# A change to a kernel

A Trainium2 kernel in raw Bass. Each change is traced through the code before it is run; then its result is given, and at the end why.

## The inputs

From the reference program:

~~~python
kernel_name = 'mk_hybrid_d1_jaxref_r8_817ec0'
~~~

The reference program's inputs, by name, type and shape:

~~~text
L0_attn_a_data: float32 [2, 512, 512]
L0_attn_a_mask: int32 [512, 512]
L0_attn_a_weight: float32 [512, 512]
L0_attn_a_bias: float32 [512]
L0_attn_b_in_proj_w: float32 [18560, 512]
L0_attn_b_conv_w: float32 [10240, 1, 4]
L0_attn_b_conv_b: float32 [10240]
L0_attn_b_dt_bias: float32 [128]
L0_attn_b_A_log: float32 [128]
L0_attn_b_D: float32 [128]
L0_attn_b_norm_w: float32 [8192]
L0_attn_b_out_proj_w: float32 [512, 8192]
L0_ffn_gate_w: int32 [512, 1792]
L0_ffn_gate_z: int32 [4, 1792]
L0_ffn_gate_s: float32 [4, 1792]
L0_ffn_up_w: int32 [512, 1792]
L0_ffn_up_z: int32 [4, 1792]
L0_ffn_up_s: float32 [4, 1792]
L0_ffn_down_w: int32 [1792, 512]
L0_ffn_down_z: int32 [14, 512]
L0_ffn_down_s: float32 [14, 512]
~~~

## The kernel

This version passes the check below. Parts that the changes do not touch are left out, as marked.

~~~python
from contextlib import ExitStack
import concourse.bass as bass
from concourse import mybir
P = 128
F32 = mybir.dt.float32
F32R = mybir.dt.float32r
BF16 = mybir.dt.bfloat16
I32 = mybir.dt.int32
ALU = mybir.AluOpType
ACT = mybir.ActivationFunctionType
AX_X = mybir.AxisListType.X
B, S, D = 2, 512, 512
T = B * S // P
KT = D // P
LN_EPS = 1e-5
BLK = 32
I = 1792
IT = I // P
PAIRS = IT // 2
GU = 2 * KT * P
H, HD, NS, CS = 128, 64, 128, 128
G = 8
INNER = H * HD
# ... lines 24 to 26 left out
CPB = S // CS
HG = H // G
PAD = TAPS - 1
QG = HG // 2
PAIR = 2 * HD
JP = INNER // PAIR
K = B * JP
OFFC = CPB - 1
HALF = 4
TPS = CPB // HALF
PASSES = ((0, 0), (0, 1), (1, 0))
def build(nc, x_in, mask_t, wa_t, bias_a, w_in, conv_w, conv_b, dt_bias, a_log, d_res, norm_w, w_out,
          gu_w, gu_z, gu_s, dn_w, dn_z, dn_s, x_mid, e_t, a_parts, out):
    with ExitStack() as ctx:
        def sem(name):
            return ctx.enter_context(nc.semaphore(name))
        def scope():
            inner = ExitStack()
            def sb(name, shape, dt=F32):
                return inner.enter_context(nc.sbuf_tensor(name, shape, dt))
            return inner, sb
        def banks(name):
            inner = ExitStack()
            return inner, [inner.enter_context(nc.psum_tensor(f"{name}{i}", [P, 512], F32)) for i in range(8)]
        banks_ctx, bank = banks("bank")
        ident = ctx.enter_context(nc.sbuf_tensor("ident", [P, P], F32))
        tri = ctx.enter_context(nc.sbuf_tensor("tri", [P, P], F32))
        ones = ctx.enter_context(nc.sbuf_tensor("ones", [P, P], F32))
# ... lines 55 to 72 stand in the diff
                    feed(t)
                nc.vector.bn_stats(n.stats[:, t], n.x[:, t]).then_inc(n.stats_done, 1)
            dve.wait_ge(n.stats_done, 6 * i + 2)
            for t in (2 * i, 2 * i + 1):
                nc.vector.bn_aggr(n.mv[:, t], n.stats[:, t]).then_inc(n.stats_done, 1)
            dve.wait_ge(n.stats_done, 6 * i + 4)
            nc.vector.tensor_scalar(n.rstd[:, 2 * i:2 * i + 2], n.mv[:, 2 * i:2 * i + 2, 1], LN_EPS, None, ALU.add)\
                .then_inc(n.stats_done, 1)
        def norm_root(act, n, i):
            act.wait_ge(n.stats_done, 6 * i + 5)
            nc.scalar.activation(n.rstd[:, 2 * i:2 * i + 2], n.rstd[:, 2 * i:2 * i + 2], ACT.Sqrt)\
                .then_inc(n.std_done, 1)
# ... lines 85 to 90 stand in the diff
                wait.wait_ge(n.turned, t - 1)
            api.tensor_scalar(n.xn[:, t % 2], n.x[:, t], n.mv[:, t, 0:1], n.rstd[:, t:t + 1],
                              ALU.subtract, ALU.mult).then_inc(n.xn_done, 1)
        def norm_turn(pe, n, t):
            pe.wait_ge(n.xn_done, t + 1)
# ... lines 96 to 131 stand in the diff
                self.dn_f = sb(name + "_dn_f", [P, D])
                self.dn = sb(name + "_dn", [P, 2, 2, D], F32R)
# ... lines 134 to 138 left out
            def load_gu(self, sp, p, j):
                def row(a):
                    return a[bass.ds(2 * p + j, 1)]
                sp.dma_start(self.gu_q[j][:], row(gu_w).rearrange("o p c -> p (o c)")).then_inc(self.gu_loaded[j], 16)
                sp.dma_start(self.gu_zr[j][:], row(gu_z).to_broadcast([P, GU])).then_inc(self.gu_loaded[j], 16)
                sp.dma_start(self.gu_sr[j][:], row(gu_s).to_broadcast([P, GU])).then_inc(self.gu_loaded[j], 16)
            def load_dn(self, sp, p, j):
                def row(a):
                    return a[bass.ds(2 * p + j, 1)]
                sp.dma_start(self.dn_q[:, j], row(dn_w).rearrange("o p c -> p (o c)")).then_inc(self.dn_loaded[j], 16)
                sp.dma_start(self.dn_zr[:, j], row(dn_z).to_broadcast([P, D])).then_inc(self.dn_loaded[j], 16)
                sp.dma_start(self.dn_sr[:, j], row(dn_s).to_broadcast([P, D])).then_inc(self.dn_loaded[j], 16)
        def ffn(name, tiles, dst, lead, also_load=None, also_after=None):
            xr, n, lnt = tiles.xr, tiles.n, tiles.lnt
            gu_q, gu_zr, gu_sr, gu_f, gu = tiles.gu_q, tiles.gu_zr, tiles.gu_sr, tiles.gu_f, tiles.gu
# ... lines 154 to 159 left out
            dn_hi, dn_lo = sem(name + "_dn_hi"), sem(name + "_dn_lo")
# ... lines 161 to 167 stand in the diff
                    body(p, False)
                body(PAIRS - 1, True)
            with nc.Block() as block:
                @block.sync
                def _(sp):
# ... lines 173 to 187 left out
                    def deq_gu(p, j):
                        dve.wait_ge(gu_loaded[j], 48 * p + 48)
                        nc.vector.tensor_tensor(gu_q[j][:].bitcast(F32), gu_q[j][:], gu_zr[j][:], ALU.subtract)\
                            .then_inc(gu_sub, 1)
                        dve.wait_ge(gu_sub, 2 * p + (j + 1))
                        if not (isinstance(p, int) and p == 0 and j == 0):
                            dve.wait_ge(gu_lo, 2 * p + j)
                        nc.vector.tensor_tensor(gu_f[:], gu_q[j][:].bitcast(F32), gu_sr[j][:], ALU.mult)\
                            .then_inc(gu_deq, 1)
# ... lines 197 to 258 left out
                    def high_gu(p, j):
                        act.wait_ge(gu_deq, 2 * p + (j + 1))
                        if not (isinstance(p, int) and p == 0):
                            act.wait_ge(u_mm, 4 * p + (2 * j - 2))
                        nc.scalar.activation(gu[:, j, 0], gu_f[:], ACT.Copy).then_inc(gu_hi, 1)
# ... lines 264 to 294 left out
                def _(pe):
                    def body(p, last, first=False):
# ... lines 297 to 315 left out
                        for t in range(T):
# ... lines 317 to 320 left out
                            for i, (j, (a, b)) in enumerate((j, ab) for j in range(2) for ab in PASSES):
                                mm = nc.tensor.matmul(dn_bank[t % 4][:], h[:, j, a, t * P:(t + 1) * P], dn[:, j, b],
# ... lines 323 to 327 left out
                        body(p, False)
# ... lines 329 to 335 stand in the diff
        bias_sb = sb("bias_sb", [P, D])
        rowsum = sb("rowsum", [P, KT * (D // BLK)])
        block_on = sb("block_on", [P, KT * (D // BLK)])
        scope_a.close()
        early, sb = scope()
# ... lines 341 to 348 stand in the diff
        w_sb = sb("w_sb", [P, WR, 2, KT * P], F32R)
        m_w, m_stats_done = sem("m_weights_loaded"), sem("m_stats_done")
        w_loaded = [sem(f"w_loaded{j}") for j in range(NR)]
        def load_early(sp):
# ... lines 353 to 355 left out
            sp.dma_start(d_col[:], d_res).then_inc(m_w, 16)
            sp.dma_start(dtb_col[:], dt_bias.rearrange("o h -> h o")).then_inc(m_w, 16)
            sp.dma_start(wdt_raw[:], w_in[DT_T]).then_inc(m_w, 16)
            sp.dma_start(w_raw[:, 0], w_in[B_T]).then_inc(w_loaded[0], 16)
# ... lines 360 to 366 stand in the diff
        class Mixing:
# ... lines 368 to 371 left out
            mm, biased, res = sem("a_mm"), sem("a_biased"), sem("a_res")
            NB = D // BLK
            def sync(self, sp, tiles):
                x_tiles = x_in.rearrange("(t p) d -> p t d", p=P)
                sp.dma_start(mask_sb[:], mask_t).then_inc(self.mask_loaded, 16)
                sp.dma_start(xr[:, 0:4], x_tiles[:, 0:4]).then_inc(self.loaded[0], 16)
                sp.dma_start(wa_raw[:], wa_t).then_inc(self.w_loaded, 16)
                sp.dma_start(xr[:, 4:8], x_tiles[:, 4:8]).then_inc(self.loaded[1], 16)
                sp.dma_start(bias_sb[:], bias_a.to_broadcast([P, D])).then_inc(self.biased_in, 16)
                for j in range(2):
                    tiles.load_gu(sp, 0, j)
                    tiles.load_dn(sp, 0, j)
# ... lines 384 to 451 left out
                def feed(t):
                    dve.wait_ge(self.mm, t + 1)
                    dve.wait_ge(self.biased, t + 1)
                    nc.vector.tensor_tensor(xr[:, t], xr[:, t], bank[t % 4][:], ALU.add).then_inc(self.res, 1)
                    dve.wait_ge(self.res, t + 1)
# ... lines 457 to 526 left out
            def tensor_between(self, pe, n):
                norm_turn(pe, n, 6)
                norm_turn(pe, n, 7)
                pe.wait_ge(self.res, T)
# ... lines 531 to 533 left out
        acc = xr
        scope_s, sb = scope()
        lnt = sb("m_lnt", [P, 2, KT, T * P], F32R)
# ... lines 537 to 540 left out
        psum = ExitStack()
        RING = [psum.enter_context(nc.psum_tensor(f"ring{i}", [P, 512], F32)) for i in range(3)]
        ARG = psum.enter_context(nc.psum_tensor("arg", [P, 2, S], F32))
        XT = psum.enter_context(nc.psum_tensor("xt", [P, S], F32))
        ST = psum.enter_context(nc.psum_tensor("st", [P, S], F32))
        YT = psum.enter_context(nc.psum_tensor("yt", [P, S], F32))
# ... lines 547 to 561 left out
        m_rstd = sbp("m_rstd", [P, T])
# ... lines 563 to 576 left out
        scope_p.close()
        wo_raw = sb("wo_raw", [P, 2, D])
        wo = sb("wo", [P, WOR, 2, D], F32R)
# ... lines 580 to 595 stand in the diff
        scratch_stored = sem("scratch_stored")
# ... lines 597 to 601 left out
        prj_mm, tap_done, conv_part, conv_done = sem("prj_mm"), sem("tap_done"), sem("conv_part"), sem("conv_done")
        silu_x, silu_z, silu_bc = sem("silu_x"), sem("silu_z"), sem("silu_bc")
        gram_mm, btok_mm, gt_done, btok_done = sem("gram_mm"), sem("btok_mm"), sem("gt_done"), sem("btok_done")
        arg_mm, arg_clamped, exp_done, em_done = sem("arg_mm"), sem("arg_clamped"), sem("exp_done"), sem("em_done")
        xt_mm, xdt_done, xdec_done = sem("xt_mm"), sem("xdt_done"), sem("xdec_done")
        st_mm, st_part, st_done, ce_done = sem("st_mm"), sem("st_part"), sem("st_done"), sem("ce_done")
        yt_mm, y_done, y2_done, ysq_done = sem("yt_mm"), sem("y_done"), sem("y2_done"), sem("ysq_done")
        yg_done, yg_hi, yg_lo = sem("yg_done"), sem("yg_hi"), sem("yg_lo")
        out_mm, acc_done = sem("out_mm"), sem("acc_done")
        NG = K // QG
        def need(eng, s, n):
            if n > 0:
                eng.wait_ge(s, n)
# ... lines 615 to 630 left out
        UNIT = {}
        CONVED = {}
        RINGED = {}
# ... lines 634 to 640 left out
        def gram_in(k):
            if k < 0:
                return [0]
            n, q = k // QG + 1, k % QG
            return [n] if q == 5 and n < NG else []
        STEPS = K + 1 + HALF
        for k in range(-1, STEPS):
# ... lines 648 to 653 left out
            grams = [("gram", 0), ("btok", 0)] if k < 0 else []
# ... lines 655 to 660 stand in the diff
            return XT if n else ring_bank(("gram", n))
        def btok_bank(n):
            return ST if n else ring_bank(("btok", n))
# ... lines 664 to 668 left out
        def unit_batch(unit):
            kind, i = unit
# ... lines 671 to 679 stand in the diff
                        if u < NR:
# ... lines 681 to 711 left out
                for k in range(K + 1):
                    load_units(k + 1)
                    if k + 1 < K:
# ... lines 715 to 725 stand in the diff
                        return
                    kind, i = RING_AT[at]
# ... lines 728 to 825 left out
                def project_out(i, t):
                    dst = ring_bank(("out", (i, t)))
                    ring_free(("out", (i, t)))
                    pe.wait_ge(yg_lo, HALF * (i + 1))
                    pe.wait_ge(wo_lo, HALF * (i + 1))
                    for m, (j, (yp, wp)) in enumerate((j, ab) for j in range(HALF * i, HALF * (i + 1))
                                                      for ab in PASSES):
# ... lines 833 to 838 stand in the diff
                        pe.wait_ge(m_lo, t - 5)
                    for k in range(KT):
                        mm = nc.tensor.transpose(LN_BANK[t][:, k * P:(k + 1) * P], m_xn[:, t % 4, k * P:(k + 1) * P],
                                                 ident[:])
                    mm.then_inc(m_turned, 1)
                def project_dt(b):
                    pe.wait_ge(m_lo, 4 * b + 4)
                    pe.wait_ge(wdt_lo, 1)
                    for i, (k, (wp, xp)) in enumerate((k, ab) for k in range(KT) for ab in PASSES):
                        mm = nc.tensor.matmul(ARG[:, b], wdt[:, wp, k * P:(k + 1) * P], lnt[:, xp, k, b * S:(b + 1) * S],
# ... lines 849 to 855 stand in the diff
                            mm = nc.tensor.transpose((XT, ST)[b][:, c * H:(c + 1) * H], dt_h[:, at:at + CS], ident[:])
                        mm.then_inc(dtt_mm, 1)
                def cumulate():
                    for b in range(B):
                        pe.wait_ge(adt_done, b + 1)
                        for c in range(CPB):
                            mm = nc.tensor.matmul(ARG[:, b, c * CS:(c + 1) * CS], a_dt[:, b, c * H:(c + 1) * H], tri[:],
# ... lines 863 to 897 left out
                for k in range(STEPS):
                    if 0 < k < K - 1:
                        project(("x", k + 1))
                    if 1 <= k <= K:
                        outputs(k - 1)
# ... lines 903 to 922 stand in the diff
                    need(act, prj_mm, u - WR + 1)
# ... lines 924 to 947 left out
                def copy_btok(n):
                    act.wait_ge(btok_mm, n + 1)
                    need(act, st_mm, QG * (n - 1))
                    nc.scalar.activation(b_tok[:, n % 2], btok_bank(n)[:, 0:OFFC * NS], ACT.Copy)\
                        .then_inc(btok_done, 1)
# ... lines 953 to 961 left out
                def y_high(k):
                    act.wait_ge(yg_done, k + 1)
                    if k >= OR:
                        act.wait_ge(out_mm, CPB * ((k - OR) // HALF + 1))
                    nc.scalar.activation(ygs[:, k % OR, 0], sz[:, k % 3], ACT.Copy).then_inc(yg_hi, 1)
                def wo_high(j):
                    act.wait_ge(wo_loaded[j % 2], 16 * (j // 2 + 1))
# ... lines 969 to 985 stand in the diff
                nc.scalar.activation(a_neg[:], a_neg[:], ACT.Exp).then_inc(softplus, 1)
# ... lines 987 to 993 stand in the diff
                tap(("c", 0))
                w_high(("x", 1))
                tap(("x", 0))
                for b in range(B):
                    act.wait_ge(cum_mm, b + 1)
                    nc.scalar.activation(cum[:, b * CPB:(b + 1) * CPB].rearrange("p c l -> p (c l)"), ARG[:, b], ACT.Copy)                        .then_inc(cum_done, 1)
# ... lines 1000 to 1011 stand in the diff
# ... lines 1012 to 1014 left out
                copy_btok(0)
                for b in range(B):
# ... lines 1017 to 1023 stand in the diff
                    for j in wo_of(k):
                        wo_high(j)
                    if 0 < k < K - 1:
                        tap(("x", k + 1))
                    for unit in ahead[1:2]:
# ... lines 1029 to 1036 stand in the diff
                    if k + 1 < K:
# ... lines 1038 to 1041 left out
                    for unit in bc_units(k):
# ... lines 1043 to 1050 stand in the diff
                    dst = xc[:, i % 3] if kind == "x" else bc[:, i % 2, "bc".index(kind)]
                    src = ring_bank(unit)
# ... lines 1053 to 1061 left out
                def mask_gram(n):
                    dve.wait_ge(gram_mm, n + 1)
                    nc.vector.tensor_tensor(
                        gt[:, n % 2].rearrange("p (c l) -> p c l", l=CS),
                        gram_bank(n)[:].rearrange("p (c l) -> p c l", l=CS),
                        tri[:].rearrange("p (o l) -> p o l", o=1).to_broadcast([P, CPB, CS]),
                        ALU.mult).then_inc(gt_done, 1)
# ... lines 1069 to 1131 left out
                def accumulate(i, t):
                    at = batch(HALF * i) * CPB + t
                    dve.wait_ge(out_mm, CPB * i + t + 1)
                    if i > 0:
                        dve.wait_ge(acc_done, CPB * (i - 1) + t + 1)
                    if HALF * i % JP == 0:
                        nc.vector.tensor_copy(acc[:, at], ring_bank(("out", (i, t)))[:]).then_inc(acc_done, 1)
# ... lines 1139 to 1145 stand in the diff
                                            lnt[:, 0, :, t * P:(t + 1) * P].bitcast(F32), ALU.subtract).then_inc(m_lo, 1)
                dve.wait_ge(m_stats_done, T)
                for t in range(T):
# ... lines 1149 to 1155 stand in the diff
                    if t >= 4:
                        dve.wait_ge(m_turned, t - 3)
# ... lines 1158 to 1166 stand in the diff
                        .then_inc(pre_done, 1)
                dve.wait_ge(pre_done, B)
# ... lines 1169 to 1177 stand in the diff
                        out=a_dt[:, b].rearrange("p (c h) -> p c h", h=H),
                        in0=(XT, ST)[b][:].rearrange("p (c h) -> p c h", h=H), scalar=-1.0,
                        in1=a_neg[:].rearrange("p (o h) -> p o h", o=1).to_broadcast([P, CPB, H]),
                        op0=ALU.mult, op1=ALU.mult).then_inc(adt_done, 1)
                for b in range(B):
                    nc.vector.tensor_copy(dt_q[:, b * JP:(b + 1) * JP],
                                          (XT, ST)[b][:].rearrange("p (c j h) -> p j c h", c=CPB, h=2)).then_inc(adt_done, 1)
# ... lines 1185 to 1207 stand in the diff
                        conv(("x", k + 1))
                    if k < K:
                        scale_x(k)
                    if 1 <= k <= K:
# ... lines 1212 to 1224 stand in the diff
                    nc.gpsimd.tensor_tensor(w_sb[:, u % WR, 1], w_raw[:, u % NR], w_sb[:, u % WR, 0].bitcast(F32),
                                            ALU.subtract).then_inc(w_lo, 1)
# ... lines 1227 to 1230 left out
                def sum_squares(k):
                    part = ysq[:, batch(k) * S:(batch(k) + 1) * S]
# ... lines 1233 to 1245 left out
                nc.gpsimd.tensor_tensor(wdt[:, 1], wdt_raw[:], wdt[:, 0].bitcast(F32), ALU.subtract).then_inc(wdt_lo, 1)
                w_low(("b", 0))
                w_low(("c", 0))
                w_low(("x", 0))
# ... lines 1250 to 1256 stand in the diff
                pool.wait_ge(cum_exp, 2)
                nc.gpsimd.tensor_tensor(dec_h[:], diff[:].rearrange("p c l -> p (c l)"), dt_h[:], ALU.mult)\
                    .then_inc(dec_done, 1)
                w_low(("z", 1))
                for k in range(STEPS):
# ... lines 1262 to 1268 left out
                    if 1 <= k <= K:
# ... lines 1270 to 1337 stand in the diff
def kernel(**inputs):
# ... lines 1339 to 1343 left out
    def tiles(a, n):
# ... lines 1345 to 1375 left out
    x_mid = nc.dram_tensor("x_mid", (B * S, D), F32, kind="Internal").ap()
# ... lines 1377 to 1382 left out
~~~

## The check

Each version is built for the chip and then run in the instruction-level simulator with its race detector on. The run must end, and the outputs must be finite and agree with the reference within bounds. A version can fail by a data race, a semaphore race, a deadlock, NaN or inf, wrong values, a read of memory that it has not written, or a refusal by the build. The simulator fills memory that was never written with NaN and refuses most reads of bytes that still belong to an earlier tile.

## Change 1, to the kernel above

~~~diff
--- before.py
+++ after.py
@@ -55,18 +55,19 @@
         consts_zero = sem("consts_zero")
         consts_ready = sem("consts_ready")
         class Norm:
-            def __init__(self, name, sb, x):
-                self.x, self.lnt = x, None
+            def __init__(self, name, sb, x, banks):
+                self.x, self.lnt, self.xn, self.banks = x, None, None, banks
                 self.stats = sb(name + "_stats", [P, T, 6])
                 self.mv = sb(name + "_mv", [P, T, 2])
                 self.rstd = sb(name + "_rstd", [P, T])
-                self.xn = sb(name + "_xn", [P, 2, D])
+                self.shift = sb(name + "_shift", [P, T])
                 self.stats_done = sem(name + "_stats_done")
                 self.std_done = sem(name + "_std_done")
                 self.xn_done = sem(name + "_xn_done")
                 self.turned = sem(name + "_turned")
                 self.hi_done = sem(name + "_hi_done")
                 self.lo_done = sem(name + "_lo_done")
+                self.shift_done = sem(name + "_shift_done") if banks is None else None
         def norm_stats(dve, n, i, feed=None):
             for t in (2 * i, 2 * i + 1):
                 if feed:
@@ -85,6 +86,17 @@
         def norm_inverse(dve, n, i):
             dve.wait_ge(n.std_done, i + 1)
             nc.vector.reciprocal(n.rstd[:, 2 * i:2 * i + 2], n.rstd[:, 2 * i:2 * i + 2]).then_inc(n.stats_done, 1)
+        def norm_shift(dve, n, i):
+            dve.wait_ge(n.stats_done, 6 * i + 6)
+            nc.vector.scalar_tensor_tensor(out=n.shift[:, 2 * i:2 * i + 2], in0=n.mv[:, 2 * i:2 * i + 2, 0], scalar=-1.0,
+                                           in1=n.rstd[:, 2 * i:2 * i + 2], op0=ALU.mult, op1=ALU.mult)\
+                .then_inc(n.shift_done, 1)
+        def norm_center_act(act, n, t):
+            act.wait_ge(n.shift_done, t // 2 + 1)
+            if t >= 2:
+                act.wait_ge(n.turned, t - 1)
+            nc.scalar.activation(n.xn[:, t % 2], n.x[:, t], ACT.Identity, bias=n.shift[:, t:t + 1],
+                                 scale=n.rstd[:, t:t + 1]).then_inc(n.xn_done, 1)
         def norm_center(wait, api, n, t):
             wait.wait_ge(n.stats_done, 6 * (t // 2) + 6)
             if t >= 2:
@@ -96,36 +108,46 @@
             if t >= 4:
                 pe.wait_ge(n.lo_done, t - 3)
             for k in range(KT):
-                last = nc.tensor.transpose(bank[4 + t % 4][:, k * P:(k + 1) * P],
+                last = nc.tensor.transpose(n.banks[t % 4][:, k * P:(k + 1) * P],
                                            n.xn[:, t % 2, k * P:(k + 1) * P], ident[:])
             last.then_inc(n.turned, 1)
         def norm_high(act, n, t):
             act.wait_ge(n.turned, t + 1)
             nc.scalar.activation(n.lnt[:, 0, :, t * P:(t + 1) * P],
-                                 bank[4 + t % 4][:].rearrange("p (k c) -> p k c", k=KT),
+                                 n.banks[t % 4][:].rearrange("p (k c) -> p k c", k=KT),
                                  ACT.Copy).then_inc(n.hi_done, 1)
         def norm_low(dve, n, t):
             dve.wait_ge(n.hi_done, t + 1)
             nc.vector.tensor_tensor(n.lnt[:, 1, :, t * P:(t + 1) * P],
-                                    bank[4 + t % 4][:].rearrange("p (k c) -> p k c", k=KT),
+                                    n.banks[t % 4][:].rearrange("p (k c) -> p k c", k=KT),
                                     n.lnt[:, 0, :, t * P:(t + 1) * P].bitcast(F32),
                                     ALU.subtract).then_inc(n.lo_done, 1)
         x_sb_ctx = ExitStack()
         xr = x_sb_ctx.enter_context(nc.sbuf_tensor("xr", [P, T, D], F32))
         ysq = x_sb_ctx.enter_context(nc.sbuf_tensor("ysq", [P, B * S], F32))
         eps_row = x_sb_ctx.enter_context(nc.sbuf_tensor("eps_row", [P, T], F32))
+        x_row = x_sb_ctx.enter_context(nc.sbuf_tensor("x_row", [P, D], F32))
+        def sb_x(name, shape, dt=F32):
+            return x_sb_ctx.enter_context(nc.sbuf_tensor(name, shape, dt))
+        n2 = Norm("n2", sb_x, xr, None)
+        nw = sb_x("nw", [P, JP])
+        d_col = sb_x("d_col", [P, JP])
         class FfnTiles:
-            def __init__(self, name, xr, with_residual):
+            def __init__(self, name, xr, banks, norm=None):
                 self.scope, sb = scope()
-                self.xr = xr
-                self.n = Norm(name + "_n", sb, xr)
-                self.gu_q = [sb(f"{name}_gu_q{j}", [P, GU], I32) for j in range(2)]
-                self.gu_zr = [sb(f"{name}_gu_zr{j}", [P, GU], I32) for j in range(2)]
-                self.gu_sr = [sb(f"{name}_gu_sr{j}", [P, GU]) for j in range(2)]
-                self.x_end = sb(name + "_x_end", [P, T, D]) if with_residual else None
+                self.xr, self.banks = xr, banks
+                self.n = norm or Norm(name + "_n", sb, xr, banks[4:8])
+                self.gu_q = [sb(name + "_gu_q0", [P, GU], I32)]
+                self.gu_zr = [sb(name + "_gu_zr0", [P, GU], I32)]
+                self.gu_sr = [sb(name + "_gu_sr0", [P, GU])]
+                self.gu_f = sb(name + "_gu_f", [P, GU])
+                self.x_end = sb(name + "_x_end", [P, CPB, D]) if norm else None
+                self.n.xn = sb(name + "_xn", [P, 2, D])
                 self.n.lnt = self.lnt = sb(name + "_lnt", [P, 2, KT, T * P], F32R)
-                self.gu_f = sb(name + "_gu_f", [P, GU])
                 self.gu = sb(name + "_gu", [P, 2, 2, GU], F32R)
+                self.gu_q.append(sb(name + "_gu_q1", [P, GU], I32))
+                self.gu_zr.append(sb(name + "_gu_zr1", [P, GU], I32))
+                self.gu_sr.append(sb(name + "_gu_sr1", [P, GU]))
                 self.dn_q = sb(name + "_dn_q", [P, 2, D], I32)
                 self.dn_zr = sb(name + "_dn_zr", [P, 2, D], I32)
                 self.dn_sr = sb(name + "_dn_sr", [P, 2, D])
@@ -161,7 +183,7 @@
             g_mm, u_mm, silu_done = sem(name + "_g_mm"), sem(name + "_u_mm"), sem(name + "_silu_done")
             hf_done, h_hi, h_lo = sem(name + "_hf_done"), sem(name + "_h_hi"), sem(name + "_h_lo")
             dn_mm, res_done, stored = sem(name + "_dn_mm"), sem(name + "_res_done"), sem(name + "_stored")
-            g_bank, u_bank, dn_bank = bank[0:2], bank[2:4], bank[4:8]
+            g_bank, u_bank, dn_bank = tiles.banks[0:2], tiles.banks[2:4], tiles.banks[4:8]
             TOK = T * P // 2
             def loops(eng, body):
                 with eng.Fori(0, PAIRS - 1) as p:
@@ -329,7 +351,8 @@
                     body(PAIRS - 1, True)
         NR, WR, WOR, OR = 2, 4, 2 * HALF - 1, 2 * HALF
         scope_a, sb = scope()
-        na = Norm("na", sb, xr)
+        na = Norm("na", sb, xr, bank[4:8])
+        na.xn = sb("na_xn", [P, 2, D])
         blocks = sb("blocks", [P, P])
         mask_sb = sb("mask_sb", [P, KT, D], I32)
         wa_raw = sb("wa_raw", [P, KT, D])
@@ -341,8 +364,6 @@
         wdt_raw = sb("wdt_raw", [P, KT * P])
         cw = sb("cw", [P, CONV // P, TAPS])
         cb = sb("cb", [P, CONV // P])
-        nw = sb("nw", [P, JP])
-        d_col = sb("d_col", [P, JP])
         dtb_col = sb("dtb_col", [P, 1])
         m_stats = sb("m_stats", [P, T, 6])
         w_raw = sb("w_raw", [P, NR, KT * P])
@@ -360,7 +381,7 @@
             sp.dma_start(w_raw[:, 1], w_in[C_T]).then_inc(w_loaded[1], 16)
         def mixer_stats(t):
             nc.vector.bn_stats(m_stats[:, t], xr[:, t]).then_inc(m_stats_done, 1)
-        f1 = FfnTiles("f1", xr, False)
+        f1 = FfnTiles("f1", xr, bank)
         na.lnt = f1.lnt
         scope_w, sb = scope()
         wa = sb("wa", [P, 2, KT, D], F32R)
@@ -580,16 +601,13 @@
         ygs = sb("ygs", [P, OR, 2, S], F32R)
         scope_s.close()
         early.close()
-        f2 = FfnTiles("f2", acc, True)
-        e_x = sem("e_x_loaded")
         LN_BANK = [XT, ST, YT] + RING + [XT, ST]
-        m_root = sem("m_root")
         m_xn_done, m_turned, m_hi, m_lo = sem("m_xn_done"), sem("m_turned"), sem("m_hi"), sem("m_lo")
         a_in, wdt_hi, wdt_lo = sem("a_log_loaded"), sem("wdt_hi"), sem("wdt_lo")
         dt_mm, pre_done = sem("dt_mm"), sem("pre_done")
-        softplus, dt_done, dtt_mm = sem("softplus"), sem("dt_done"), sem("dtt_mm")
+        softplus, dtt_mm = sem("softplus"), sem("dtt_mm")
         adt_done, cum_mm, cum_done = sem("adt_done"), sem("cum_mm"), sem("cum_done")
-        diff_done, cum_exp, dec_done = sem("diff_done"), sem("cum_exp"), sem("dec_done")
+        cum_exp, dec_done = sem("cum_exp"), sem("dec_done")
         dect_mm, decq_done = sem("dect_mm"), sem("decq_done")
         diag_done, last_mm, last_done = sem("diag_done"), sem("last_mm"), sem("last_done")
         parts_done, rest_done = sem("parts_done"), sem("rest_done")
@@ -655,6 +673,15 @@
             for banked in made[:first] + grams + made[first:] + [("out", it) for it in out_tiles(k)]:
                 RINGED[banked] = len(RINGED)
         RING_AT = sorted(RINGED, key=RINGED.get)
+        psum.close()
+        banks_ctx, bank_e = banks("bank_e")
+        last = RINGED["out", (K // HALF - 1, CPB - 1)] % 3
+        n2.banks = bank_e[4:8]
+        f2 = FfnTiles("f2", acc, [bank_e[i] for i in ((last + 1) % 3, last, (last + 2) % 3, 3, 4, 5, 6, 7)], n2)
+        e_x, x_row_in = sem("e_x_loaded"), sem("x_row_in")
+        ssq_mm, mean_done, root_done = sem("ssq_mm"), sem("mean_done"), sem("root_done")
+        factor_done, end_done = sem("factor_done"), sem("end_done")
+        SUM_AT, END_AT, END_STEP = JP + 6, JP + 12, 6
         def ring_bank(banked):
             return RING[RINGED[banked] % 3]
         def gram_bank(n):
@@ -671,9 +698,8 @@
             return i // G if kind in "bc" else batch(i)
         def wo_of(k):
             return [k - 2] if 2 <= k <= K + 1 else []
-        with nc.Block() as block:
-            @block.sync
-            def _(sp):
+        class Mixer:
+            def sync(self, sp, tiles):
                 def load_units(k):
                     for unit in units_of(k):
                         u = UNIT[unit]
@@ -715,11 +741,18 @@
                         load_args(k + 1)
                     if k >= 1:
                         load_out(k - 1)
+                    for t in range(CPB):
+                        if k == END_AT - 4 + END_STEP * t:
+                            need(sp, end_done, t)
+                            sp.dma_start(x_row[:], x_mid[t * P:(t + 1) * P, :]).then_inc(x_row_in, 16)
                 sp.wait_ge(prj_mm, NU)
-                f2.load_gu(sp, 0, 0)
-                sp.dma_start(f2.x_end[:], x_mid.rearrange("(t p) d -> p t d", p=P)).then_inc(e_x, 16)
-            @block.tensor
-            def _(pe):
+                tiles.load_gu(sp, 0, 0)
+                sp.dma_start(tiles.x_end[:], x_mid.rearrange("(t p) d -> p t d", p=P)[:, CPB:T]).then_inc(e_x, 16)
+                sp.wait_ge(yg_lo, K)
+                tiles.load_gu(sp, 0, 1)
+                for j in range(2):
+                    tiles.load_dn(sp, 0, j)
+            def tensor(self, pe, n):
                 def ring_free(banked):
                     at = RINGED[banked] - 3
                     if at < 0:
@@ -833,6 +866,18 @@
                         mm = nc.tensor.matmul(dst[:], ygs[:, j % OR, yp, t * P:(t + 1) * P], wo[:, j % WOR, wp],
                                               start=(m == 0), stop=(m == 3 * HALF - 1))
                     mm.then_inc(out_mm, 1)
+                def square_sums(b):
+                    pe.wait_ge(ysq_done, JP * (b + 1))
+                    if b == 0:
+                        pe.wait_ge(st_done, SUM_AT)
+                        dst = ST[:, OFFC * PAIR:OFFC * PAIR + CPB]
+                    else:
+                        pe.wait_ge(em_done, K)
+                        dst = ARG[:, 0, 0:CPB]
+                    for t in range(CPB):
+                        at = b * S + t * P
+                        mm = nc.tensor.matmul(dst[:, t:t + 1], ysq[:, at:at + P], ones[:, 0:1], start=True, stop=True)
+                    mm.then_inc(ssq_mm, 1)
                 def turn_norm(t):
                     pe.wait_ge(m_xn_done, t + 1)
                     if t >= 6:
@@ -849,7 +894,7 @@
                                               start=(i == 0), stop=(i == 3 * KT - 1))
                     mm.then_inc(dt_mm, 1)
                 def turn_dt():
-                    pe.wait_ge(dt_done, 1)
+                    pe.wait_ge(pre_done, B + 2)
                     for b in range(B):
                         for c in range(CPB):
                             at = b * S + c * CS
@@ -903,20 +948,40 @@
                     if k < K:
                         arguments(k)
                         turn_x(k)
-                    for n in gram_in(k):
-                        turn_b(n)
+                    for g in gram_in(k):
+                        turn_b(g)
                     if k + 1 < K:
                         project(("z", k + 1))
                     for unit in bc_units(k):
                         project(unit)
                     for i, t in out_tiles(k):
                         project_out(i, t)
-                    for n in gram_in(k):
-                        gram(n)
+                    for g in gram_in(k):
+                        gram(g)
+                    if k == SUM_AT:
+                        square_sums(0)
                     if k < K:
                         states(k)
-            @block.scalar
-            def _(act):
+                    if k == K + 1:
+                        pe.wait_ge(em_done, K)
+                        norm_turn(pe, n, 0)
+                        pe.wait_ge(xdt_done, K)
+                        norm_turn(pe, n, 1)
+                        square_sums(1)
+                    if k == K + 2:
+                        pe.wait_ge(st_done, K)
+                        norm_turn(pe, n, 2)
+                        pe.wait_ge(y_done, K)
+                        norm_turn(pe, n, 3)
+                norm_turn(pe, n, 4)
+                norm_turn(pe, n, 5)
+                pe.wait_ge(mean_done, B)
+                pe.wait_ge(acc_done, CPB * (K // HALF) - 1)
+            def tensor_between(self, pe, n):
+                norm_turn(pe, n, 6)
+                norm_turn(pe, n, 7)
+                pe.wait_ge(acc_done, CPB * (K // HALF))
+            def scalar(self, act, n, high_gu):
                 def w_high(unit):
                     u = UNIT[unit]
                     act.wait_ge(w_loaded[u % NR], 16 * (u // NR + 1))
@@ -969,17 +1034,17 @@
                     if j >= WOR:
                         act.wait_ge(out_mm, CPB * ((j - WOR) // HALF + 1))
                     nc.scalar.activation(wo[:, j % WOR, 0], wo_raw[:, j % 2], ACT.Copy).then_inc(wo_hi, 1)
-                def norm_high(t):
+                def mixer_norm_high(t):
                     act.wait_ge(m_turned, t + 1)
                     nc.scalar.activation(lnt[:, 0, :, t * P:(t + 1) * P],
                                          LN_BANK[t][:].rearrange("p (k c) -> p k c", k=KT), ACT.Copy).then_inc(m_hi, 1)
                 act.wait_ge(m_w, 96)
                 nc.scalar.activation(wdt[:, 0], wdt_raw[:], ACT.Copy).then_inc(wdt_hi, 1)
                 act.wait_ge(m_stats_done, 2 * T + 1)
-                nc.scalar.activation(m_rstd[:], m_rstd[:], ACT.Sqrt).then_inc(m_root, 1)
+                nc.scalar.activation(m_rstd[:], m_rstd[:], ACT.Sqrt).then_inc(softplus, 1)
                 w_high(("b", 0))
                 for t in range(T):
-                    norm_high(t)
+                    mixer_norm_high(t)
                     if t == 1:
                         w_high(("c", 0))
                 act.wait_ge(a_in, 16)
@@ -987,7 +1052,7 @@
                 w_high(("x", 0))
                 act.wait_ge(pre_done, B + 1)
                 nc.scalar.activation(low[:], low[:], ACT.Exp).then_inc(softplus, 1)
-                act.wait_ge(softplus, 2)
+                act.wait_ge(softplus, 3)
                 nc.scalar.activation(low[:], low[:], ACT.Ln, bias=1.0).then_inc(softplus, 1)
                 tap(("b", 0))
                 w_high(("z", 0))
@@ -1000,12 +1065,12 @@
                 act.wait_ge(cum_done, B)
                 nc.scalar.activation(parts[:, 0], cum[:].rearrange("p c l -> p (c l)"), ACT.Copy).then_inc(parts_done, 1)
                 nc.scalar.activation(e_end[:], cum[:, :, CS - 1], ACT.Exp).then_inc(cum_exp, 1)
-                act.wait_ge(diff_done, 1)
+                act.wait_ge(rest_done, 1)
                 nc.scalar.activation(diff[:], diff[:], ACT.Exp).then_inc(cum_exp, 1)
-                act.wait_ge(rest_done, 1)
+                act.wait_ge(rest_done, 2)
                 nc.scalar.activation(parts[:, 1], rest[:], ACT.Copy).then_inc(parts_done, 1)
                 nc.scalar.activation(e_cum[:], cum[:].rearrange("p c l -> p (c l)"), ACT.Exp).then_inc(cum_exp, 1)
-                act.wait_ge(rest_done, 2)
+                act.wait_ge(rest_done, 3)
                 nc.scalar.activation(parts[:, 2], rest[:], ACT.Copy).then_inc(parts_done, 1)
                 tap(("x", 1))
                 w_high(("z", 1))
@@ -1017,7 +1082,16 @@
                     act.wait_ge(last_mm, b + 1)
                     nc.scalar.activation(e_last[:, b * CPB:(b + 1) * CPB].rearrange("p c h -> p (c h)"), (ST, YT)[b][:],
                                          ACT.Copy).then_inc(last_done, 1)
+                def factor_root(b):
+                    act.wait_ge(mean_done, b + 1)
+                    part = eps_row[:, b * CPB:(b + 1) * CPB]
+                    nc.scalar.activation(part, part, ACT.Sqrt).then_inc(root_done, 1)
                 for k in range(STEPS):
+                    if k == SUM_AT + 2:
+                        factor_root(0)
+                    for i in range(2):
+                        if k == END_AT + (2 * i + 1) * END_STEP + 2:
+                            norm_root(act, n, i)
                     ahead = units_of(k + 1)
                     for unit in ahead[0:1]:
                         w_high(unit)
@@ -1029,8 +1103,8 @@
                         w_high(unit)
                     if k < K:
                         exponent(k)
-                    for n in gram_in(k):
-                        copy_btok(n)
+                    for g in gram_in(k):
+                        copy_btok(g)
                     if 1 <= k <= K:
                         y_high(k - 1)
                         square(k - 1)
@@ -1043,8 +1117,26 @@
                         tap(unit)
                         if unit[0] == "c":
                             activate_bc(unit[1])
-            @block.vector
-            def _(dve):
+                    if k == K:
+                        high_gu(0, 0)
+                        norm_center_act(act, n, 0)
+                        norm_center_act(act, n, 1)
+                    if k == K + 1:
+                        norm_high(act, n, 0)
+                        norm_center_act(act, n, 2)
+                        norm_high(act, n, 1)
+                        norm_center_act(act, n, 3)
+                        factor_root(1)
+                        norm_high(act, n, 2)
+                        norm_high(act, n, 3)
+                for i in range(2, 4):
+                    norm_root(act, n, i)
+                    norm_center_act(act, n, 2 * i)
+                    norm_center_act(act, n, 2 * i + 1)
+                    norm_high(act, n, 2 * i)
+                    norm_high(act, n, 2 * i + 1)
+                high_gu(0, 1)
+            def vector(self, dve, n, deq_gu):
                 def conv(unit):
                     kind, i = unit
                     v, tile = CONVED[unit], w_tile(unit) - X_T
@@ -1139,7 +1231,7 @@
                     else:
                         nc.vector.tensor_tensor(acc[:, at], acc[:, at], ring_bank(("out", (i, t)))[:], ALU.add)\
                             .then_inc(acc_done, 1)
-                def norm_low(t):
+                def mixer_norm_low(t):
                     dve.wait_ge(m_hi, t + 1)
                     nc.vector.tensor_tensor(lnt[:, 1, :, t * P:(t + 1) * P],
                                             LN_BANK[t][:].rearrange("p (k c) -> p k c", k=KT),
@@ -1149,7 +1241,7 @@
                     nc.vector.bn_aggr(m_mv[:, t], m_stats[:, t]).then_inc(m_stats_done, 1)
                 dve.wait_ge(m_stats_done, 2 * T)
                 nc.vector.tensor_scalar(m_rstd[:], m_mv[:, :, 1], LN_EPS, None, ALU.add).then_inc(m_stats_done, 1)
-                dve.wait_ge(m_root, 1)
+                dve.wait_ge(softplus, 1)
                 nc.vector.reciprocal(m_rstd[:], m_rstd[:]).then_inc(m_stats_done, 1)
                 dve.wait_ge(m_stats_done, 2 * T + 2)
                 for t in range(T):
@@ -1158,9 +1250,9 @@
                     nc.vector.tensor_scalar(m_xn[:, t % 4], xr[:, t], m_mv[:, t, 0:1], m_rstd[:, t:t + 1],
                                             ALU.subtract, ALU.mult).then_inc(m_xn_done, 1)
                     if t >= 2:
-                        norm_low(t - 2)
-                norm_low(T - 2)
-                norm_low(T - 1)
+                        mixer_norm_low(t - 2)
+                mixer_norm_low(T - 2)
+                mixer_norm_low(T - 1)
                 for b in range(B):
                     dve.wait_ge(dt_mm, b + 1)
                     nc.vector.tensor_scalar(pre[:, b * S:(b + 1) * S], ARG[:, b], dtb_col[:], None, ALU.add)\
@@ -1169,9 +1261,9 @@
                 nc.vector.scalar_tensor_tensor(out=low[:], in0=pre[:], scalar=-1.0, in1=pre[:], op0=ALU.mult,
                                                op1=ALU.min).then_inc(pre_done, 1)
                 conv(("b", 0))
-                dve.wait_ge(softplus, 3)
+                dve.wait_ge(softplus, 4)
                 nc.vector.scalar_tensor_tensor(out=dt_h[:], in0=pre[:], scalar=0.0, in1=low[:], op0=ALU.max,
-                                               op1=ALU.add).then_inc(dt_done, 1)
+                                               op1=ALU.add).then_inc(pre_done, 1)
                 for b in range(B):
                     dve.wait_ge(dtt_mm, b + 1)
                     nc.vector.scalar_tensor_tensor(
@@ -1185,23 +1277,82 @@
                 conv(("c", 0))
                 dve.wait_ge(cum_done, B)
                 nc.vector.tensor_tensor(diff[:], cum[:, :, CS - 1:CS].to_broadcast([P, T, CS]), cum[:],
-                                        ALU.subtract).then_inc(diff_done, 1)
+                                        ALU.subtract).then_inc(rest_done, 1)
                 conv(("x", 0))
                 dve.wait_ge(parts_done, 1)
                 nc.vector.tensor_tensor(rest[:], cum[:].rearrange("p c l -> p (c l)"), parts[:, 0], ALU.subtract)                    .then_inc(rest_done, 1)
                 dve.wait_ge(parts_done, 2)
-                dve.wait_ge(rest_done, 1)
+                dve.wait_ge(rest_done, 2)
                 nc.vector.tensor_tensor(rest[:], rest[:], parts[:, 1], ALU.subtract).then_inc(rest_done, 1)
                 mask_gram(0)
                 for b in range(B):
                     dve.wait_ge(dect_mm, b + 1)
                     nc.vector.tensor_copy(dec_q[:, b * JP:(b + 1) * JP],
                                           XT[:].rearrange("p (c j h) -> p j c h", c=CPB, h=2)).then_inc(decq_done, 1)
+                def factor_mean(b):
+                    dve.wait_ge(ssq_mm, b + 1)
+                    if b == 0:
+                        dve.wait_ge(st_mm, SUM_AT + 1)
+                    src = ARG[:, 0, 0:CPB] if b else ST[:, OFFC * PAIR:OFFC * PAIR + CPB]
+                    nc.vector.tensor_scalar(eps_row[:, b * CPB:(b + 1) * CPB], src, 1.0 / INNER, LN_EPS,
+                                            ALU.mult, ALU.add).then_inc(mean_done, 1)
+                def factor(b):
+                    dve.wait_ge(root_done, b + 1)
+                    part = eps_row[:, b * CPB:(b + 1) * CPB]
+                    nc.vector.reciprocal(part, part).then_inc(factor_done, 1)
+                def end_tile(t):
+                    b = t // CPB
+                    dve.wait_ge(acc_done, CPB * (JP // HALF * (b + 1) - 1) + t % CPB + 1)
+                    dve.wait_ge(factor_done, b + 1)
+                    if b:
+                        dve.wait_ge(e_x, 16)
+                        x = f2.x_end[:, t - CPB]
+                    else:
+                        dve.wait_ge(x_row_in, 16 * (t + 1))
+                        x = x_row[:]
+                    nc.vector.scalar_tensor_tensor(out=acc[:, t], in0=acc[:, t], scalar=eps_row[:, t:t + 1], in1=x,
+                                                   op0=ALU.mult, op1=ALU.add).then_inc(end_done, 1)
+                    dve.wait_ge(end_done, t + 1)
+                    nc.vector.bn_stats(n.stats[:, t], acc[:, t]).then_inc(n.stats_done, 1)
+                def end_pair(i):
+                    dve.wait_ge(n.stats_done, 6 * i + 2)
+                    for t in (2 * i, 2 * i + 1):
+                        nc.vector.bn_aggr(n.mv[:, t], n.stats[:, t]).then_inc(n.stats_done, 1)
+                    dve.wait_ge(n.stats_done, 6 * i + 4)
+                    nc.vector.tensor_scalar(n.rstd[:, 2 * i:2 * i + 2], n.mv[:, 2 * i:2 * i + 2, 1], LN_EPS, None, ALU.add)\
+                        .then_inc(n.stats_done, 1)
                 for k in range(STEPS + 1):
+                    if k == SUM_AT + 3:
+                        factor(0)
+                    for t in range(CPB):
+                        if k == END_AT + END_STEP * t:
+                            end_tile(t)
+                            if t % 2:
+                                end_pair(t // 2)
+                    for i in range(2):
+                        if k == END_AT + (2 * i + 1) * END_STEP + 4:
+                            norm_inverse(dve, n, i)
+                            norm_shift(dve, n, i)
+                    if k == K + 2:
+                        factor_mean(1)
                     if 2 <= k <= K + 1:
                         y_low(k - 2)
                     for i, t in out_tiles(k - 1):
                         accumulate(i, t)
+                    if k == K + 1:
+                        norm_low(dve, n, 0)
+                        norm_low(dve, n, 1)
+                    if k == K + 2:
+                        factor(1)
+                        norm_low(dve, n, 2)
+                    if k > K + 1:
+                        end_tile(CPB + k - K - 2)
+                    if k == K + 2:
+                        norm_low(dve, n, 3)
+                    if k == K + 3:
+                        end_pair(2)
+                        norm_inverse(dve, n, 2)
+                        norm_shift(dve, n, 2)
                     if k < K:
                         decay_c(k)
                     if k + 1 < K:
@@ -1212,13 +1363,24 @@
                         gate(k - 1)
                     if k < K:
                         mask_em(k)
+                        if k == SUM_AT:
+                            factor_mean(0)
                         carry(k)
-                    for n in gram_in(k):
-                        mask_gram(n)
+                    for g in gram_in(k):
+                        mask_gram(g)
                     for unit in bc_units(k):
                         conv(unit)
-            @block.gpsimd
-            def _(pool):
+                    if k == K:
+                        deq_gu(0, 0)
+                end_pair(3)
+                norm_low(dve, n, 4)
+                norm_low(dve, n, 5)
+                norm_inverse(dve, n, 3)
+                norm_shift(dve, n, 3)
+                norm_low(dve, n, 6)
+                norm_low(dve, n, 7)
+                deq_gu(0, 1)
+            def gpsimd(self, pool, n, low_gu):
                 def w_low(unit):
                     u = UNIT[unit]
                     pool.wait_ge(w_hi, u + 1)
@@ -1250,7 +1412,7 @@
                 w_low(("z", 0))
                 w_low(("x", 1))
                 pool.wait_ge(cum_exp, 1)
-                pool.wait_ge(dt_done, 1)
+                pool.wait_ge(pre_done, B + 2)
                 nc.gpsimd.tensor_tensor(pre[:].rearrange("p (c h) -> p c h", h=H), ident[:].rearrange("p (o h) -> p o h", o=1).to_broadcast([P, T, H]),
                                         e_end[:].rearrange("p (c o) -> p c o", o=1).to_broadcast([P, T, H]),
                                         ALU.mult).then_inc(diag_done, 1)
@@ -1270,68 +1432,9 @@
                         sum_squares(k - 1)
                     for unit in ahead[2:]:
                         w_low(unit)
-        psum.close()
-        banks_ctx, bank = banks("bank_e")
-        class Ending:
-            ssq_mm, mean_done, root_done = sem("ssq_mm"), sem("mean_done"), sem("root_done")
-            factor_done, done = sem("factor_done"), sem("e_done")
-            def sync(self, sp, tiles):
-                tiles.load_gu(sp, 0, 1)
-                for j in range(2):
-                    tiles.load_dn(sp, 0, j)
-            def gpsimd(self, pool, n, low_gu):
-                for t in range(4):
-                    norm_center(pool, nc.gpsimd, n, t)
                 low_gu(0, 0)
-                for t in range(4, T):
-                    norm_center(pool, nc.gpsimd, n, t)
                 low_gu(0, 1)
-            def vector(self, dve, n, deq_gu):
-                dve.wait_ge(self.ssq_mm, 1)
-                nc.vector.tensor_scalar(eps_row[:], bank[0][:, 0:T], 1.0 / INNER, LN_EPS, ALU.mult, ALU.add)\
-                    .then_inc(self.mean_done, 1)
-                deq_gu(0, 0)
-                dve.wait_ge(self.root_done, 1)
-                nc.vector.reciprocal(eps_row[:], eps_row[:]).then_inc(self.factor_done, 1)
-                dve.wait_ge(self.factor_done, 1)
-                dve.wait_ge(e_x, 16)
-                def feed(t):
-                    nc.vector.scalar_tensor_tensor(out=acc[:, t], in0=acc[:, t], scalar=eps_row[:, t:t + 1],
-                                                   in1=f2.x_end[:, t], op0=ALU.mult, op1=ALU.add).then_inc(self.done, 1)
-                    dve.wait_ge(self.done, t + 1)
-                for i in range(T // 2):
-                    norm_stats(dve, n, i, feed)
-                    norm_inverse(dve, n, i)
-                    if i > 0:
-                        norm_low(dve, n, 2 * i - 2)
-                        norm_low(dve, n, 2 * i - 1)
-                norm_low(dve, n, T - 2)
-                norm_low(dve, n, T - 1)
-                deq_gu(0, 1)
-            def scalar(self, act, n, high_gu):
-                act.wait_ge(self.mean_done, 1)
-                nc.scalar.activation(eps_row[:], eps_row[:], ACT.Sqrt).then_inc(self.root_done, 1)
-                high_gu(0, 0)
-                for i in range(T // 2):
-                    norm_root(act, n, i)
-                    if i > 0:
-                        norm_high(act, n, 2 * i - 2)
-                        norm_high(act, n, 2 * i - 1)
-                norm_high(act, n, T - 2)
-                norm_high(act, n, T - 1)
-                high_gu(0, 1)
-            def tensor(self, pe, n):
-                for t in range(T):
-                    mm = nc.tensor.matmul(bank[0][:, t:t + 1], ysq[:, t * P:(t + 1) * P], ones[:, 0:1],
-                                          start=True, stop=True)
-                mm.then_inc(self.ssq_mm, 1)
-                for t in range(4):
-                    norm_turn(pe, n, t)
-                pe.wait_ge(self.mean_done, 1)
-            def tensor_between(self, pe, n):
-                for t in range(4, T):
-                    norm_turn(pe, n, t)
-        ffn("f2", f2, out, Ending())
+        ffn("f2", f2, out, Mixer())
         f2.scope.close()
         x_sb_ctx.close()
         banks_ctx.close()
~~~

### Trace

1. Inventory, in diff order.
- `Norm` takes `banks`, loses its own `xn`, and gains `shift`, plus `shift_done` when `banks is None`.
- `norm_shift` (Vector) and `norm_center_act` (Scalar) are new. `norm_turn`, `norm_high` and `norm_low` use `n.banks`.
- `x_row`, `n2`, `nw` and `d_col` join the long-lived scope. `FfnTiles` is reordered, and `x_end` shrinks to CPB tiles. The FFN banks come from `tiles.banks`.
- `na.xn` is in `scope_a`. `m_root`, `dt_done` and `diff_done` merge into `softplus`, `pre_done` and `rest_done`.
- `psum.close()` and `bank_e` come before the mixer body, and `f2.banks` is permuted by `last`.
- The mixer block becomes class `Mixer`, the lead of `ffn("f2")`. `Ending` is removed and its work is spread over the mixer steps. Loop variable `n` becomes `g`.

2. Constants: JP=64, K=128, CPB=4, HALF=4, STEPS=133, SUM_AT=70, END_AT=76. End tiles 0..3 fall at Vector k=76, 82, 88, 94; `norm_root` at Scalar k=84 and 96; `norm_inverse` at Vector k=86 and 98.

3. Can the merged semaphores be met by the wrong increment?
- `softplus` is incremented by Scalar only: Sqrt 1, a_neg 2, Exp 3, Ln 4. The waits are 1, 3 and 4.
- `pre_done` is Vector only: 2 adds, `low` 3, `dt_h` 4. Tensor and GpSimd wait `B + 2` = 4.
- `rest_done` is Vector only: diff 1, rest 2, rest 3. Scalar waits 1, 2, 3, and the second Vector subtract waits 2.
Each has one incrementing engine whose queue is FIFO, so the values name the right instruction.

4. Bottom of SBUF in `scope_a`: stats 192, mv 64, rstd 32, shift 32, xn 4096, blocks 512, mask 8192, wa_raw 8192, bias 2048, rowsum 256, block_on 256. The sum is 23872 bytes. `early` without `nw` and `d_col` holds wdt_raw 2048, w_raw 4096, w_sb 16384, m_stats 192 and dtb 4, plus cw and cb. With CONV at 80 tiles and 4 taps those are 1280 and 320, giving 24324; 66 tiles would give 24044. Does `scope_a` run into f1, whose gate tiles load during Mixing? It ends below `early` either way, so no.

5. f2 overlay: q0, zr0, sr0 and gu_f take 16384, x_end reaches 24576, xn 28672, lnt 61440, gu 77824. The first four lie over `early`; x_end spills a few hundred bytes into `m_lnt`, and xn lies inside `m_lnt`. The loads of q0 and x_end come after `sp.wait_ge(prj_mm, NU)`, and at that point no projection reads `w_sb` or `m_lnt`. Vector writes gu_f only after `gu_loaded[0]` reaches 48, which follows the loads of q0, zr0 and sr0. Scalar writes xn at k=128, after its taps and z work have consumed the last projections. The tail of `lnt[:, 1]`, `gu` and the q1/dn tiles lie over buffers whose declarations are left out, so their lifetime cannot be checked. `sp.wait_ge(yg_lo, K)` guards the last loads.

6. Square sums for batch 0. Tensor at k=70 waits `ysq_done` 64 and `st_done` 70, then writes ST columns 384..387. `states(70)` follows into ST. A start flag clears bits, not data (the Trainium skill, PSUM page), and these four columns are not accumulated again. Does Vector read ST while Tensor writes it? `dve.wait_ge(st_mm, SUM_AT + 1)` makes it wait for states(70). The next ST writer needs `carry(70)`, which is later on Vector. If another engine reads ST in states handling, that line is left out. Scalar's root at k=72 waits mean_done 1, and Vector's `factor(0)` at k=73 waits root_done 1. The chain is ordered, with no cycle.

7. End tiles of batch 0. At t=0 Vector waits acc_done 4·15+1=61, factor_done 1 and x_row_in 16. The load of row t at SP k=72+6t waits `end_done` ≥ t, so x_row is never overwritten while being read and only one DMA is in flight on `x_row_in`. SP at k=78 blocks on the Vector step at k=76, after units through 79 are loaded, so nothing Vector needs is held back. stats_done goes 1, 2, 4, 5, then 6 at k=86, before tile 2 adds 7 at k=88. Pair 1 waits 8 and 10, and reaches 12 at k=98. `norm_shift` waits 6 and 12.

8. Centering on Scalar: x·rstd + (−mean·rstd) equals the old result. `shift_done` comes after the reciprocal, so it covers rstd too. [P,1] bias and scale are legal for an activation. The `xn` reuse waits `turned` ≥ t−1.

9. Bank map: bank_e 0..2 are RING, 3 and 4 ARG, 5 XT, 6 ST, 7 YT. `n2.banks` = ARG[1], XT, ST, YT. The Tensor turns at k=129 wait em_done 128 (ARG) and xdt_done 128 (XT); at k=130, st_done 128 (ST) and y_done 128 (YT). The xdec values were consumed by states(127), earlier on Tensor. Square sums 1 use ARG[0], bank 3, which becomes `u_bank[1]`; `mean_done` B is waited before the FFN. `g_bank[0]` and `u_bank[0]` are the two rings not used last, covered by acc_done 127. `g_bank[1]` is the last ring, covered by 128 in `tensor_between`. The permutation agrees with the waits.

10. Deadlock search in the tail.
- k=128: Vector gates 127, then `deq_gu(0, 0)`. Scalar does y_high(127) first, then waits gu_deq. There is no cycle.
- k=129: Vector does y_low(127), then norm_low 0 and 1, waiting hi_done 2. Scalar gives it before `factor_root(1)`. Tensor's turns 0 and 1 need xn_done 2, from Scalar at k=128.
- k=130: Vector's factor_mean(1) needs Tensor's k=129 square sums, ysq_done 128 included. Scalar roots; Vector's factor(1) then passes. norm_low 2 needs turn 3 of the count, from Tensor at k=130. Tile 4 needs acc_done 125 if the last group's tiles are accumulated from k=130 on, which STEPS implies; `out_tiles` is left out.
- k=131: end_pair(2) reaches stats_done 17. Scalar's norm_root(2) comes after its loop, and nothing earlier on Scalar waits on Vector's k=131. The inverse gives 18 and shift_done 3.

11. After the loops. Scalar centers 4 and 5, then norm_high(4) waits turned 5. Tensor's turn 4 needs lo_done 1 and xn_done 5, both met; turn 5 likewise. Vector accumulates (31,3), ends tile 7, runs end_pair(3) at 23, then norm_low 4 and 5. norm_root(3) follows norm_high(5), then inverse 3 and shift 4. Turns 6 and 7 are in `tensor_between`; the first FFN half needs tiles 0..3. GpSimd's `low_gu(0, 0)` follows its loop and frees `deq_gu(0, 1)`. This closes.

12. Names. The parameter `n` would be shadowed by `for n in gram_in(k)`, but the printed loops use `g`. `mixer_norm_high` and `mixer_norm_low` no longer hide the shared helpers. `last` in `norm_turn` is local. The older `bank` is still used only by Mixing and f1. `nw` and `d_col` keep their loader, `load_early`.

13. Weighing. No printed line gives a fault. The riskiest new access is the read of ST by `factor_mean(0)` beside the states stream, closed by `dve.wait_ge(st_mm, SUM_AT + 1)`. The early writes into the f2 overlay of the hidden mixer buffers (`gu`, the tail of `lnt`) leave a residual chance of a data race. The forecast is a pass.

Verdict before the run: it passes the check (chance of passing: 74 in 100).

### Result

The version passed the check. It also gave the right result on a Trainium2 chip.

## Why change 1 passed

A near version failed with a data race:

~~~text
RaceCondition: Single-core race (core 0)
READ(nw) without proper synchronization with prior op WRITE(f2_gu_q0) that updates f2_gu_loaded0 to 16, but this READ only waited on f2_gu_loaded0 >= 0. The prior op is SDMA packets on HWDGE queue of SP (qSPDynamicHW) engines 0,1,2,3,4,5,6,7,8,9,10,11,12,13,14,15 (#1168 on engine 0).
Prior Instruction I-3469 :  SP DMACopy wait:S[prj_mm]>=288 out=[dt.int32@f2_gu_q0_set:[[1024, 128], [1, 1024]]] in=[dt.int32@gu_w_set:[[1024, 128], [1, 1024]]] queue=qSPDynamicHW mode=Copy oob_is_err=True cce_op=AluOpType.bypass single_packet=False ant_dge_precooked=True  update:S[f2_gu_loaded0]+=16
[cut]
~~~

From that version to this one:

~~~diff
--- before.py
+++ after.py
@@ -131,4 +131,6 @@
             return x_sb_ctx.enter_context(nc.sbuf_tensor(name, shape, dt))
         n2 = Norm("n2", sb_x, xr, None)
+        nw = sb_x("nw", [P, JP])
+        d_col = sb_x("d_col", [P, JP])
         class FfnTiles:
             def __init__(self, name, xr, banks, norm=None):
@@ -363,6 +365,4 @@
         cw = sb("cw", [P, CONV // P, TAPS])
         cb = sb("cb", [P, CONV // P])
-        nw = sb("nw", [P, JP])
-        d_col = sb("d_col", [P, JP])
         dtb_col = sb("dtb_col", [P, 1])
         m_stats = sb("m_stats", [P, T, 6])
@@ -1122,4 +1122,5 @@
                         norm_center_act(act, n, 0)
                         norm_center_act(act, n, 1)
+                    if k == K + 1:
                         norm_high(act, n, 0)
                         norm_center_act(act, n, 2)
~~~

The riskiest change is where `f2` now starts. `FfnTiles` used to open with its norm buffers and `xn` (192 + 64 + 32 + 4096 = 4384 bytes). Now `n2` lives outside the scope and `xn` comes later, so `gu_q[0]` fills bytes 0 to 4095.

In the near version, `early` holds `wdt_raw` 2048, `cw` 1280 and `cb` 320 (taking 80 convolution tiles and 4 taps, as in step 4; the definitions are left out), then `nw` at 3648 and `d_col` at 3904. Both lie wholly or partly under `gu_q[0]`. Its load waits for `sp.wait_ge(prj_mm, NU)`, which is 288 in the message. That wait proves the projections are finished. It does not cover the last reads of `nw`, and the message shows such a read racing with the DMA write of `f2_gu_q0`. Those readers are in left-out lines.

This version declares `nw = sb_x("nw", [P, JP])` and `d_col = sb_x("d_col", [P, JP])` in the long-lived scope, so no `f2` tile overlays them. The other hunk moves Scalar's `norm_high(act, n, 0)` and the calls after it from step K to `if k == K + 1:`. It touches neither `nw` nor the wait before the `gu_q[0]` load, so the reported race is removed by the new declarations. What it repairs is not in the message shown; printed lines suggest a deadlock, because `norm_high(act, n, 0)` at step K would wait for a turn that Tensor makes at K + 1, after output work that needs `wo_high` from Scalar's own step K + 1 (inferred, as `out_tiles` is left out). In the passing kernel before the change, the 4384-byte offset kept `gu_q[0]` clear of both, as they ended at byte 4160.

The deciding rule comes from the message: with no barrier between, a DMA write over old bytes needs a wait or an explicit drain covering every compute instruction that reads them.

The trace in hindsight. The forecast was right, but the deciding place was passed over. Step 5 put `gu_q[0]` over `early` and checked only that "no projection reads `w_sb` or `m_lnt`". Step 12 noted only that `nw` and `d_col` "keep their loader"; neither asked why they moved. `cw` and `cb`, at bytes 2048 to 3647, still lie under `gu_q[0]`, and their readers went unexamined. The pass shows no race reported there; the ordering line is not printed. Steps 5, 6 and 10 rested on left-out lines; the run found no fault in the `lnt` and `gu` overlay, the ST use or the tail.

To carry over. When tiles of a scope that reuses freed SBUF are reordered or moved out, recompute the offsets and list every small buffer now under the first early DMA. Check that its wait covers the last reader of each, not only of the large weight buffers.
